# A change to a kernel

A Trainium2 kernel in Tile for eight cores. Each change is traced through the code before it is run; then its result is given, and at the end why.

## The inputs

The reference program's inputs, by name, type and shape, before any split over the cores:

~~~text
L0_attn_query: bfloat16 [4, 1024, 128]
L0_attn_Wq: bfloat16 [128, 128]
L0_attn_bq: bfloat16 [128]
L0_attn_Wk: bfloat16 [128, 128]
L0_attn_bk: bfloat16 [128]
L0_attn_Wv: bfloat16 [128, 128]
L0_attn_bv: bfloat16 [128]
L0_attn_Wo: bfloat16 [128, 128]
L0_attn_bo: bfloat16 [128]
L0_ffn_Wr: bfloat16 [128, 64]
L0_ffn_br: bfloat16 [64]
L0_ffn_Wup: bfloat16 [64, 128, 32]
L0_ffn_bup: bfloat16 [64, 32]
L0_ffn_Wgate: bfloat16 [64, 128, 32]
L0_ffn_bgate: bfloat16 [64, 32]
L0_ffn_Wdown: bfloat16 [64, 32, 128]
L0_ffn_bdown: bfloat16 [64, 128]
L0_c: bfloat16 [4, 128]
L0_wmod: bfloat16 [128, 768]
~~~

## The kernel

This version passes the check below. Parts that the changes do not touch are left out, as marked.

~~~python
import contextlib
import ml_dtypes
import numpy as np
import concourse.bass as bass
from concourse import mybir
A = mybir.AluOpType
F = mybir.ActivationFunctionType
X = mybir.AxisListType.X
ENG = mybir.EngineType
f32 = mybir.dt.float32
bf = mybir.dt.bfloat16
f32r = mybir.dt.float32r
GROUPS = [list(range(8))]
MAGIC = 8388608.0
SCL = 1.0 / (8.0 ** 0.5 + 1e-8)
T0 = 2.0 ** np.array([-12, -10, -9, -8.25, -7.7, -7.3, -7, -6.7, -6.4, -6.1, -5.85, -5.6, -5.35, -5.05, -4.6, -3.5])
NT = 16
NACT = 5
OFFS = np.array([-32.0, 0.0, 32.0])
WIN = 16
def input_shard_spec():
    return {
        "L0_attn_query": (("core_a", "core_b"), None, None),
        "L0_c": (("core_a", "core_b"), None),
    }
def _bf(a):
    return np.ascontiguousarray(np.asarray(a, np.float64).astype(ml_dtypes.bfloat16))
def _tables():
    p = np.arange(128)
    t = np.stack([256 * sh + 2 * p + v for sh in range(2) for v in range(2)], 1)
# ... lines 31 to 48 left out
def _consts():
# ... lines 50 to 56 left out
    r = np.arange(32)
    def top(a):
        o = z(128, a.shape[1])
        o[: a.shape[0]] = a
        return o
# ... lines 62 to 70 left out
    B = (own[:, None] == own[None, :]).astype(float)
# ... lines 72 to 90 left out
    c["iota"] = np.tile(np.arange(1, WIN + 1), (128, 1))
    U = 1.0 / T0
    c["dU"] = np.tile(np.diff(U), (128, 1))
    c["nT"] = np.tile(-T0, (128, 1))
    c["offs"] = np.tile(np.concatenate([OFFS, 64 + OFFS]) - WIN / 2, (128, 1))
# ... lines 96 to 102 left out
def kernel(tc, ins, outs):
# ... lines 104 to 118 left out
    I = {k[3:]: v for k, v in ins.items()}
    xq = I["attn_query"]
    V, S_, PL, PE = nc.vector, nc.scalar, nc.gpsimd, nc.tensor
    with tc.sbuf_pool(name="cst", bufs=1) as P, tc.psum_pool(name="ps", bufs=1) as PS, tc.manual_schedule(
        engines={ENG.PE, ENG.Activation, ENG.DVE, ENG.Pool}
    ), contextlib.ExitStack() as stack:
        def T(shape, dt, name):
            return P.tile(shape, dt, name=name)
        def load(eng, src, shape, dt, name):
            t = T(shape, dt, name)
            eng.dma_start(out=t[:], in_=src)
            return t
        def ps(name, tag, shape=(128, 512), dt=f32):
            return PS.tile(list(shape), dt, name=name, tag=tag)
        def dram(a, name):
            return nc.inline_tensor(a, name=name)
        x = T([128, 8, 128], bf, "x")
# ... lines 136 to 151 left out
        C = {k: cst[:, a:b] for k, (a, b) in cviews.items()}
# ... lines 153 to 193 left out
        tj = T([128, 4], f32, "tj")
        def warm(n, tag, cols=512):
            w = ps(f"warm{nc_count[0]}", tag)
            nc_count[0] += 1
            for _ in range(n):
                PE.matmul(w[:, 0:cols], lhsT=wz[:, 0:128], rhs=wz[:, 0:cols], start=True, stop=True)
        nc_count = [0]
        def preload(func):
            S_.activation(out=tj[:, 0:1], in_=eps5[:], func=func)
        warm(30, "d")
        th = T([128, 2], f32, "th")
        S_.activation(out=th[:, 0:1], in_=cT[:], func=F.Tanh, scale=0.5)
        preload(F.Sqrt)
        def lnorm_stats(src, n, nm):
            st = T([128, n, 6], f32, nm + "st")
            for j in range(n):
# ... lines 210 to 218 left out
            return s
        def lnorm_apply(s, src, n, dst, act):
            V.reciprocal(out=s[:, 4, :], in_=s[:, 3, :])
            V.scalar_tensor_tensor(out=s[:, 7, :], in0=s[:, 5, :], scalar=-1.0, in1=s[:, 4, :], op0=A.mult, op1=A.mult)
            for j in range(n):
                if j in act:
                    S_.activation(out=dst(j), in_=src(j), func=F.Identity, scale=s[:, 4, j : j + 1], bias=s[:, 7, j : j + 1])
                else:
                    V.tensor_scalar(out=dst(j), in0=src(j), scalar1=s[:, 5, j : j + 1], scalar2=s[:, 4, j : j + 1], op0=A.subtract, op1=A.mult)
# ... lines 228 to 232 left out
        V.tensor_scalar(out=th[:, 1:2], in0=th[:, 0:1], scalar1=1.0, scalar2=0.5, op0=A.add, op1=A.mult)
        V.tensor_tensor(out=sc[:], in0=th[:, 1:2], in1=cT[:], op=A.mult)
        V.tensor_copy(sch[:], sc[:])
        V.tensor_tensor(out=scl[:], in0=sc[:], in1=sch[:], op=A.subtract)
# ... lines 237 to 244 left out
        V.tensor_tensor(out=ev[:], in0=xh[:, 0:4, :], in1=xh[:, 4:8, :], op=A.add)
        S_.copy(out=evh[:], in_=ev[:])
        V.tensor_tensor(out=od[:], in0=xh[:, 0:4, :], in1=xh[:, 4:8, :], op=A.subtract)
        S_.copy(out=odh[:], in_=od[:])
        V.tensor_tensor(out=evl[:], in0=ev[:], in1=evh[:], op=A.subtract)
        mod = T([128, 6], f32, "mod")
        V.tensor_copy(mod[:], pm[:, 0:6])
        V.tensor_tensor(out=odl[:], in0=od[:], in1=odh[:], op=A.subtract)
# ... lines 253 to 256 left out
        V.tensor_scalar(out=ca1[:], in0=mod[:, 1:2], scalar1=1.0, scalar2=None, op0=A.add)
        V.tensor_scalar(out=cb1[:], in0=mod[:, 4:5], scalar1=1.0, scalar2=None, op0=A.add)
        V.tensor_scalar(out=sa1024[:], in0=mod[:, 0:1], scalar1=1024.0, scalar2=None, op0=A.mult)
# ... lines 260 to 264 left out
        PL.tensor_scalar(out=scbh[:], in0=onesb[:], scalar1=scf[:, 0:1], scalar2=None, op0=A.mult)
        PL.tensor_scalar(out=scbl[:], in0=onesb[:], scalar1=scf[:, 1:2], scalar2=None, op0=A.mult)
# ... lines 267 to 272 left out
        PL.tensor_scalar(out=browf[:], in0=brow[:], scalar1=1024.0, scalar2=None, op0=A.mult)
        prE, prO, piE, piO = ps("prE", "a0"), ps("prO", "a1"), ps("piE", "f0"), ps("piO", "f1")
        pn = ps("pn", "c")
        E, O = slice(0, 256), slice(256, 512)
        def dft(out, l, r, col, start, stop):
            for k in range(4):
                PE.matmul(out[:, 0:256], lhsT=l[:, k, :], rhs=r[:, k, col], start=start and k == 0, stop=stop and k == 3)
# ... lines 280 to 294 left out
        acc = T([128, 8], f32, "acc")
        def evac_h(half, pr, pi, i):
            S_.activation(out=hr[:, half], in_=pr[:, 0:256], func=F.Identity, scale=ca1[:], accum_out=acc[:, i : i + 1])
            V.tensor_scalar(out=hi[:, half], in0=pi[:, 0:256], scalar1=ca1[:], scalar2=0.0, op0=A.mult, op1=A.add, accum_out=acc[:, 2 + i : 3 + i])
        evac_h(E, prE, piE, 0)
        V.tensor_scalar(out=hr[:, 0:1], in0=hr[:, 0:1], scalar1=sa1024[:], scalar2=None, op0=A.add)
        evac_h(O, prO, piO, 1)
        V.tensor_scalar(out=hr[:, 512:513], in0=pn[:, 0:1], scalar1=ca1[:], scalar2=None, op0=A.mult)
# ... lines 303 to 321 left out
        V.tensor_tensor(out=sq[:, 512:513], in0=qr[:, 512:513], in1=qr[:, 512:513], op=A.mult)
        S_.activation(out=sq[:, 256:513], in_=sq[:, 256:513], func=F.Sqrt)
        pe = ps("pe", "a0")
        pe2 = ps("pe2", "f0")
        PE.matmul(pe2[0:32, 0:1], lhsT=C["neg"][0:1, :], rhs=one_f[:, 0:1], start=True, stop=False)
        PE.matmul(pk[:, E], lhsT=wqf[:, 1, :], rhs=hr[:, E], start=True, stop=False)
# ... lines 328 to 332 left out
        PE.matmul(pny[:, 1:2], lhsT=wqf[:, 1, :], rhs=hr[:, 512:513], start=True, stop=True)
        en = T([32, 257], f32, "en")
        V.tensor_copy(en[:, 0:256], pe[0:32, 0:256])
        V.tensor_copy(en[:, 256:257], pe2[0:32, 0:1])
        ks = T([128, 513], f32, "ks")
        qk = T([128, 513], f32, "qk")
        S_.copy(out=qr[:, 0:512], in_=pq[:])
        preload(F.Exp)
        pg = ps("pg", "a1")
        for i, c0 in enumerate((256, 640)):
            PE.matmul(pg[:, i * 128 : i * 128 + 128], lhsT=scbh[:], rhs=wmod[:, c0 : c0 + 128], start=True, stop=False)
# ... lines 344 to 347 left out
        S_.activation(out=gmx[:], in_=pg[:, 0:256], func=F.Abs)
        m8 = T([32, 64], f32, "m8")
        ew = [T([32, 257], f32, "ew0"), T([32, 257], f32, "ew1")]
        cur = en
        for r in range(8):
            V.max(out=m8[:, r * 8 : r * 8 + 8], in_=cur[:])
            if r < 7:
                V.match_replace(out=ew[r % 2][:], in_to_replace=m8[:, r * 8 : r * 8 + 8], in_values=cur[:], imm_value=-1.0)
                cur = ew[r % 2]
        sums = T([128, 2, 32], f32, "sums")
        PL.tensor_tensor(out=acc[:, 4:6], in0=acc[:, 0:4].rearrange("p (a b) -> p a b", a=2)[:, :, 0], in1=acc[:, 0:4].rearrange("p (a b) -> p a b", a=2)[:, :, 1], op=A.add)
        PL.tensor_scalar(out=acc[:, 4:5], in0=acc[:, 4:5], scalar1=hr[:, 512:513], scalar2=sa1024[:], op0=A.add, op1=A.add)
        PL.tensor_scalar(out=sums[:, 0, :], in0=onesf[:, 0:32], scalar1=acc[:, 4:5], scalar2=None, op0=A.mult)
        PL.tensor_scalar(out=sums[:, 1, :], in0=onesf[:, 0:32], scalar1=acc[:, 5:6], scalar2=None, op0=A.mult)
        hds = T([32, 2, 128], f32, "hds")
        hdt = C["hdt"][0:32, :].rearrange("p (a b) -> p a b", a=2)
        PL.tensor_scalar(out=hds[:], in0=hdt, scalar1=1.0 / 513, scalar2=None, op0=A.mult)
        br4 = T([1, 4, 64], bf, "br4")
        PL.tensor_copy(br4[:], br[:].unsqueeze(1).to_broadcast([1, 4, 64]))
        PL.tensor_tensor(out=qk[:], in0=qr[:], in1=ks[:], op=A.mult)
        pv4 = ps("pv4", "d")
        PE.matmul(pv4[0:32, 256:384], lhsT=sums[:, 0, :], rhs=wqf[:, 0, :], start=True, stop=False)
# ... lines 370 to 372 left out
        vT = T([128, 4, 128], f32, "vT")
        vN = T([1, 128], f32, "vN")
        pv = ps("pv", "b")
        for ck in range(4):
# ... lines 377 to 380 left out
        S_.copy(out=vb[:], in_=pv4[0:32, 256:512].rearrange("p (a b) -> p a b", a=2))
        S_.copy(out=vN[:], in_=pv4[0:1, 0:128])
        S_.copy(out=vT[:].rearrange("p a b -> p (a b)"), in_=pv[:])
        eq = T([32, 2, 2, 128], bf, "eq")
        for c in (1, 0):
            for hh in range(2):
                PL.tensor_tensor(out=eq[:, c, hh, :], in0=hds[:, hh, :], in1=vb[:, c, :], op=A.mult)
        wog = T([128, 128], bf, "wog")
        bog = T([1, 2, 128], bf, "bog")
        for i in range(2):
            sl = slice(i * 128, i * 128 + 128)
            PL.tensor_scalar(out=gsg[:, sl], in0=gs_[:, sl], scalar1=0.0, scalar2=2.0, op0=A.is_ge, op1=A.mult)
            PL.tensor_scalar(out=gsg[:, sl], in0=gsg[:, sl], scalar1=-1.0, scalar2=None, op0=A.add)
            PL.tensor_scalar(out=gmx[:, sl], in0=gmx[:, sl], scalar1=0.25, scalar2=None, op0=A.max)
            PL.tensor_tensor(out=gg[:, sl], in0=gsg[:, sl], in1=gmx[:, sl], op=A.mult)
            if i == 0:
                PL.tensor_tensor(
                    out=bog[:],
                    in0=bo[:].unsqueeze(1).to_broadcast([1, 2, 128]),
                    in1=gg[0:1, 0:128].unsqueeze(1).to_broadcast([1, 2, 128]),
                    op=A.mult,
                )
                PL.tensor_tensor(out=wog[:], in0=wqkv[:, 3, :], in1=gg[:, 0:128], op=A.mult)
        psc = ps("psc", "f0")
        PE.matmul(psc[0:32, 0:256], lhsT=C["hdE"], rhs=qk[:, E], start=True, stop=False)
        PE.matmul(psc[0:32, 0:256], lhsT=C["hdO"], rhs=qk[:, O], start=False, stop=True)
        PE.matmul(psc[0:32, 256:257], lhsT=C["hdE"], rhs=qk[:, 512:513], start=True, stop=True)
        um = T([32, 257], bf, "um")
        ex = T([32, 257], bf, "ex")
        pxs = [ps("pxA", "e"), None]
        def px_base(u):
            sl = slice(2 * u, 2 * u + 2)
            PE.matmul(pxs[u][:, 0:256], lhsT=identb, rhs=xo[:, sl, :].rearrange("p a b -> p (a b)"), start=True, stop=False)
            PE.matmul(pxs[u][:, 0:256], lhsT=one, rhs=bog[:].rearrange("p a b -> p (a b)"), start=False, stop=False)
        warm(7, "a1")
        pab = ps("pab", "c")
        PE.matmul(pab[0:32, 0:64], lhsT=C["SA"][0:32, :], rhs=m8[:], start=True, stop=True)
        PE.matmul(pab[0:32, 64:128], lhsT=C["SB"][0:32, :], rhs=m8[:], start=True, stop=True)
        warm(5, "a1")
        mb = T([32, 128], f32, "mb")
        wm = T([32, 65], f32, "wm")
        mx = T([32, 8], f32, "mx")
        V.tensor_copy(mb[:], pab[0:32, 0:128])
        V.tensor_tensor(out=wm[:, 0:63], in0=mb[:, 0:63], in1=mb[:, 126:63:-1], op=A.min)
        V.tensor_copy(wm[:, 63:65], mb[:].rearrange("p (a b) -> p a b", a=2)[:, :, 63])
        V.tensor_reduce(out=mx[:, 0:1], in_=wm[:], axis=X, op=A.max)
        V.tensor_scalar(out=mx[:, 0:1], in0=mx[:, 0:1], scalar1=1.0 - 2.0 ** -21, scalar2=None, op0=A.mult)
        V.tensor_scalar(out=um[:], in0=en[:], scalar1=mx[:, 0:1], scalar2=None, op0=A.is_lt)
        scm = T([32, 257], f32, "scm")
        V.scalar_tensor_tensor(out=scm[:], in0=um[:], scalar=-1e30, in1=psc[0:32, 0:257], op0=A.mult, op1=A.add)
        V.tensor_reduce(out=mx[:, 1:2], in_=scm[:], axis=X, op=A.max)
        chunks = [(0, 0), (1, 0), (0, 1), (1, 1)]
        pu = ps("pu", "a1")
        puy = ps("puy", "d")
        for i, (ck, hh) in enumerate(chunks):
            PE.matmul(puy[:, i * 128 : i * 128 + 128], lhsT=um[:, ck * 128 : ck * 128 + 128], rhs=eq[:, 1, hh, :], start=True, stop=True)
        for i, (ck, hh) in enumerate(chunks):
            PE.matmul(pu[:, i * 128 : i * 128 + 128], lhsT=um[:, ck * 128 : ck * 128 + 128], rhs=eq[:, 0, hh, :], start=True, stop=True)
        oib = T([128, 512], bf, "oib")
        pus = T([128, 512], bf, "pus")
        n4 = T([1, 2, 128], bf, "n4")
        S_.copy(out=oib[:], in_=puy[:])
        psw = ps("psw", "c")
        PE.matmul(psw[0:32, 0:1], lhsT=C["SW"][0:32, :], rhs=mx[:, 1:2], start=True, stop=True)
        px_base(0)
        pn4 = ps("pn4", "f0")
        PE.matmul(pn4[0:1, 0:128], lhsT=um[:, 256:257], rhs=eq[:, 0, 0, :], start=True, stop=True)
        V.tensor_scalar(out=mx[:, 2:3], in0=psw[0:32, 0:1], scalar1=mx[:, 1:2], scalar2=-SCL, op0=A.max, op1=A.mult)
        S_.activation(out=ex[:], in_=scm[:], func=F.Exp, scale=SCL, bias=mx[:, 2:3], accum_out=mx[:, 3:4])
        V.tensor_copy(pus[:], pu[:])
        V.tensor_copy(n4[:, 0, :], pn4[0:1, 0:128])
        pev = [ps("pevA", "f1"), ps("pevB", "b")]
        def irfft(l, i, start=False, stop=False):
            for u in range(2):
                PE.matmul(pev[u][:, 0:256], lhsT=l, rhs=(nyq[:, u * 256 : u * 256 + 256] if i < 0 else inv[:, i, u * 256 : u * 256 + 256]), start=start, stop=stop)
        for i in range(4):
            irfft(oib[:, i * 128 : i * 128 + 128], 4 + i, start=(i == 0))
        pxs[1] = ps("pxB", "d")
        px_base(1)
        psm = ps("psm", "c")
        PE.matmul(psm[0:32, 0:1], lhsT=C["SS"][0:32, :], rhs=mx[:, 3:4], start=True, stop=True)
        V.reciprocal(out=mx[:, 4:5], in_=psm[0:32, 0:1])
        hdn = T([32, 2, 128], bf, "hdn")
        V.tensor_scalar(out=hdn[:], in0=hdt, scalar1=mx[:, 4:5], scalar2=None, op0=A.mult)
        preload(F.Sqrt)
        irfft(pus[:, 0:128], 0)
        irfft(pus[:, 128:256], 1)
        pa = ps("pa", "a0")
        for i, (ck, hh) in enumerate(chunks):
            PE.matmul(pa[:, i * 128 : i * 128 + 128], lhsT=ex[:, ck * 128 : ck * 128 + 128], rhs=hdn[:, hh, :], start=True, stop=True)
        PE.matmul(pn4[0:1, 128:256], lhsT=ex[:, 256:257], rhs=hdn[:, 0, :], start=True, stop=True)
        irfft(pus[:, 256:384], 2)
        irfft(pus[:, 384:512], 3)
        irfft(n4[:, 0, :], -1)
        orb = T([128, 512], bf, "orb")
        vTf = vT[:].rearrange("p a b -> p (a b)")
        V.tensor_tensor(out=orb[:, 0:256], in0=vTf[:, 0:256], in1=pa[:, 0:256], op=A.mult)
        V.tensor_tensor(out=orb[:, 256:512], in0=vTf[:, 256:512], in1=pa[:, 256:512], op=A.mult)
        V.tensor_tensor(out=n4[:, 1, :], in0=vN[:], in1=pn4[0:1, 128:256], op=A.mult)
        for i in range(4):
            irfft(orb[:, i * 128 : i * 128 + 128], i)
        irfft(n4[:, 1, :], -1, stop=True)
        ot = [T([128, 256], bf, "otA"), T([128, 256], bf, "otB")]
        V.tensor_copy(ot[0][:], pev[0][:, 0:256])
        S_.copy(out=ot[1][:], in_=pev[1][:, 0:256])
        for u in range(2):
            for v in range(2):
                sl = slice(v * 128, v * 128 + 128)
                PE.matmul(pxs[u][:, sl], lhsT=ot[u][:, sl], rhs=wog[:], start=False, stop=(v == 1))
        xh2 = [T([128, 2, 128], f32, "xh2A"), T([128, 2, 128], f32, "xh2B")]
        slot = lambda j: pxs[j // 2][:, (j % 2) * 128 : (j % 2) * 128 + 128]
        s2 = lnorm_stats(slot, 4, "l2")
        lnorm_apply(s2, slot, 4, lambda j: xh2[j // 2][:, j % 2, :], (2, 3))
        pl = ps("pl", "c")
        PE.matmul(pl[:, 0:256], lhsT=one, rhs=br4[:].rearrange("p a b -> p (a b)"), start=True, stop=False)
        warm(10, "f0")
        ph = [ps("phA", "a0"), ps("phB", "a1")]
        for j in range(4):
            PE.transpose(ph[j // 2][:, (j % 2) * 128 : (j % 2) * 128 + 128], xh2[j // 2][:, j % 2, :], C["ident"])
        h2b = T([128, 512], bf, "h2b")
        V.tensor_scalar(out=h2b[:, 0:256], in0=ph[0][:, 0:256], scalar1=cb1[:], scalar2=sb, op0=A.mult, op1=A.add)
        S_.activation(out=h2b[:, 256:512], in_=ph[1][:, 0:256], func=F.Identity, scale=cb1[:], bias=sb)
        preload(F.Exp)
        warm(2, "f0")
        for j in range(4):
            PE.matmul(pl[:, j * 64 : j * 64 + 64], lhsT=h2b[:, j * 128 : j * 128 + 128], rhs=wr[:], start=False, stop=(j == 3))
        bupf = T([128, 16], f32, "bupf")
        bgatef = T([128, 16], f32, "bgatef")
        PL.tensor_copy(bupf[:], bup[:])
        PL.tensor_copy(bgatef[:], bgate[:])
        wdg = T([128, 16, 128], bf, "wdg")
        for b in range(16):
            PL.tensor_tensor(out=wdg[:, b, :], in0=wdown[:, b, :], in1=gg[:, 128:256], op=A.mult)
        bdg = T([128, 128], bf, "bdg")
        PL.tensor_tensor(out=bdg[:], in0=bdl[:], in1=gg[:, 128:256], op=A.mult)
        w6 = T([128, 6, NT], f32, "w6")
        PL.memset(w6[:, :, NT - 1 : NT], float(1.0 / T0[0]))
        hsb = T([128, 16, 512], bf, "hsb")
        usb = T([128, 8, 512], bf, "usb")
        gsb = T([128, 8, 512], bf, "gsb")
        done = [0]
        pend = []
        ON_DVE = {0: None, 14: None}
        def ffn(n):
            for _ in range(n):
                b = done[0]
                if b >= 16:
                    return
                done[0] += 1
                pu_ = ps(f"pup{b}", "a0" if b % 2 == 0 else "a1")
                pg_ = ps(f"pgt{b}", ("b", "f1", "e")[b % 3])
                PE.matmul(pg_[:], lhsT=wz[:, 0:128], rhs=wz[:], start=True, stop=True)
                PE.matmul(pu_[:], lhsT=wup[:].rearrange("p e h -> p (e h)")[:, b::16], rhs=h2b[:], start=True, stop=True)
                PE.matmul(pg_[:], lhsT=wgate[:].rearrange("p e h -> p (e h)")[:, b::16], rhs=h2b[:], start=True, stop=True)
                S_.activation(out=usb[:, b % 8, :], in_=pu_[:], func=F.Silu, bias=bupf[:, b : b + 1])
                if b in ON_DVE:
                    ON_DVE[b] = lambda b=b, pg_=pg_: V.scalar_tensor_tensor(
                        out=hsb[:, b, :], in0=pg_[:], scalar=bgatef[:, b : b + 1], in1=usb[:, b % 8, :], op0=A.add, op1=A.mult
                    )
                    continue
                S_.activation(out=gsb[:, b % 8, :], in_=pg_[:], func=F.Identity, bias=bgatef[:, b : b + 1])
                pend.append(b)
        def flush(n):
            for _ in range(n):
                if pend:
                    b = pend.pop(0)
                    PL.tensor_tensor(out=hsb[:, b, :], in0=gsb[:, b % 8, :], in1=usb[:, b % 8, :], op=A.mult)
        rm = T([128, 3, 4], f32, "rm")
        lg = T([128, 4, 64], f32, "lg")
        ex2 = T([128, 4, 64], f32, "ex2")
        plv = pl[:, 0:256].rearrange("p (a b) -> p a b", a=4)
        V.tensor_reduce(out=rm[:, 0, :], in_=plv, axis=X, op=A.max)
        V.tensor_tensor(out=lg[:], in0=plv, in1=rm[:, 0, :].unsqueeze(2).to_broadcast([128, 4, 64]), op=A.subtract)
        S_.activation(out=ex2[:], in_=lg[:], func=F.Exp)
        preload(F.Silu)
        x1 = [T([128, 256], f32, "x1A"), T([128, 256], f32, "x1B")]
        V.tensor_copy(x1[0][:], pxs[0][:, 0:256])
        V.tensor_reduce(out=rm[:, 1, :], in_=ex2[:], axis=X, op=A.add)
        V.reciprocal(out=rm[:, 2, :], in_=rm[:, 1, :])
        rs = T([128, 2, 64, 2], f32, "rs")
        V.tensor_tensor(
            out=rs[:].rearrange("p v e u -> p u v e"),
            in0=ex2[:].rearrange("p (u v) e -> p u v e", u=2),
            in1=rm[:, 2, :].rearrange("p (u v) -> p u v", u=2).unsqueeze(3).to_broadcast([128, 2, 2, 64]),
            op=A.mult,
        )
        rsf = rs[:].rearrange("p v e u -> p (v e u)")
        prt = ps("prt", "f0")
        for v in range(2):
            PE.transpose(prt[:, v * 128 : v * 128 + 128], rsf[:, v * 128 : v * 128 + 128], C["ident"])
        mine = T([128, 256], f32, "mine")
        a0 = T([128, 8, NT], bf, "a0")
        D = T([128, 256], f32, "D")
        a2 = T([128, 8, 3], f32, "a2")
        ally = [T([128, 8, 256], bf, f"ally{u}") for u in range(2)]
        cc = stack.enter_context(
            tc.collective(replica_groups=GROUPS, shared_outs=[a0[:], D[:], a2[:], ally[0][:], ally[1][:]], sems=5)
        )
        cmp = T([128, NT, 256], bf, "cmp")
        pc0 = ps("pc0", "c")
        for j in range(NT - NACT):
            V.tensor_scalar(out=cmp[:, j, :], in0=rsf, scalar1=float(np.float32(T0[j])), scalar2=None, op0=A.is_ge)
        for j in range(NT - NACT, NT):
            S_.activation(out=cmp[:, j, :], in_=rsf, func=F.Sign, bias=C["nT"][:, j : j + 1])
        ffn(2)
        order = []
        for i in range(NT - NACT):
            order.append(i)
            if i % 2 == 1 and len([o for o in order if o >= NT - NACT]) < NACT:
                order.append(NT - NACT + i // 2)
        for j in order:
            act = j >= NT - NACT
            for v in range(2):
                PE.matmul(pc0[:, j : j + 1], lhsT=cmp[:, j, v * 128 : v * 128 + 128], rhs=(halfb if act else onesb)[:, 0:1], start=(v == 0), stop=(v == 1 and not act))
            if act:
                PE.matmul(pc0[:, j : j + 1], lhsT=c128[:], rhs=one[:, 0:1], start=False, stop=True)
        c0 = T([128, NT], bf, "c0")
        V.tensor_copy(c0[:], pc0[:, 0:NT])
        def gather(d, src, i):
            cc.remote_dma_broadcast_einops(d[:], src, remote_sem=cc.sems[i], repeat="R p f -> S p R f")
            cc.wait_inc(cc.sems[i], 16, acquire=[d[:]])
        gather(a0, c0[:], 0)
        V.tensor_copy(mine[:], prt[:, 0:256])
        V.tensor_copy(x1[1][:], pxs[1][:, 0:256])
        cc.remote_dma_broadcast_einops(D[:], mine[:], remote_sem=cc.sems[1], rearrange="R (S p) f -> S (R p) f")
        cc.wait_inc(cc.sems[1], 16, acquire=[D[:]])
        flush(1)
        pn0 = ps("pn0", "f0")
        a0f = a0[:].rearrange("p a b -> p (a b)")
        PE.matmul(pn0[:, 0:128], lhsT=onesb[:], rhs=a0f, start=True, stop=True)
        PE.matmul(pn0[:, 128:256], lhsT=so[:], rhs=a0f, start=True, stop=True)
        ON_DVE[0]()
        ffn(5)
        flush(5)
        NC = T([128, 2, NT], f32, "NC")
        V.tensor_reduce(out=NC[:], in_=pn0[:, 0:256].rearrange("p (q a b) -> p q b a", q=2, a=8), axis=X, op=A.add)
        M1 = NT - 1
        df = T([128, M1], f32, "df")
        rd = T([128, 2, M1], f32, "rd")
        w0 = T([128, 2, M1], f32, "w0")
        ce = T([128, 8], f32, "ce")
        V.scalar_tensor_tensor(out=rd[:], in0=NC[:, :, 0:M1], scalar=1e-3, in1=NC[:, :, 1:NT], op0=A.add, op1=A.subtract)
        V.reciprocal(out=rd[:, 0, :], in_=rd[:, 0, :])
        V.scalar_tensor_tensor(out=w0[:, 0, :], in0=NC[:, 0, 0:M1], scalar=-65536.0, in1=rd[:, 0, :], op0=A.add, op1=A.mult)
        V.tensor_tensor(out=df[:], in0=NC[:, 1, 0:M1], in1=NC[:, 1, 1:NT], op=A.subtract)
        V.tensor_scalar(out=w0[:, 0, :], in0=w0[:, 0, :], scalar1=0.0, scalar2=1.0, op0=A.max, op1=A.min)
        V.reciprocal(out=rd[:, 1, :], in_=rd[:, 1, :])
        V.scalar_tensor_tensor(out=w0[:, 1, :], in0=w0[:, 0, :], scalar=1.0, in1=df[:], op0=A.mult, op1=A.mult, accum_out=ce[:, 0:1])
        V.tensor_tensor(out=rd[:, 1, :], in0=rd[:, 1, :], in1=C["dU"], op=A.mult)
        kx = T([128, 3], f32, "kx")
        k64 = kx[:, 2:3]
        V.tensor_scalar(out=ce[:, 1:2], in0=NC[:, 1, 0:1], scalar1=ce[:, 0:1], scalar2=-31.9, op0=A.subtract, op1=A.add)
        V.tensor_scalar(out=ce[:, 1:2], in0=ce[:, 1:2], scalar1=2.0 ** 29, scalar2=None, op0=A.add)
        V.tensor_scalar(out=k64, in0=ce[:, 1:2], scalar1=-(2.0 ** 29), scalar2=None, op0=A.add)
        r6 = T([128, 6], f32, "r6")
        V.tensor_scalar(out=r6[:], in0=C["offs"], scalar1=k64, scalar2=None, op0=A.add)
        bc = lambda a: a.unsqueeze(1).to_broadcast([128, 6, M1])
        V.tensor_tensor(out=w6[:, :, 0:M1], in0=bc(NC[:, 1, 0:M1]), in1=r6[:].unsqueeze(2).to_broadcast([128, 6, M1]), op=A.subtract)
        V.tensor_tensor(out=w6[:, :, 0:M1], in0=w6[:, :, 0:M1], in1=bc(rd[:, 1, :]), op=A.mult)
        V.scalar_tensor_tensor(out=w6[:, :, 0:M1], in0=w6[:, :, 0:M1], scalar=0.0, in1=bc(C["dU"]), op0=A.min, op1=A.max)
        u6 = T([128, 6], f32, "u6")
        t6 = T([128, 6], f32, "t6")
        V.tensor_reduce(out=u6[:], in_=w6[:], axis=X, op=A.add)
        V.reciprocal(out=t6[:], in_=u6[:])
        t6v = t6[:].rearrange("p (w o) -> p w o", w=2)
        tau = T([128, 2], f32, "tau")
# ... lines 647 to 651 left out
        junk = T([128, 2, 256], bf, "junk")
        def count(at=None):
            for w_ in range(2):
                V.tensor_scalar(
                    out=junk[:, w_, :], in0=D[:], scalar1=(at or (lambda q: tau[:, q : q + 1]))(w_), scalar2=0.0, op0=A.is_ge, op1=A.add, accum_out=cw[:, w_ : w_ + 1]
                )
        zr = T([128, 4], f32, "zr")
        lo = zr[:, 1:2]
        V.tensor_scalar(out=zr[:, 3:4], in0=k64, scalar1=0.5, scalar2=2.0, op0=A.is_lt, op1=A.mult)
        NEWTON = 2
        for it in range(NEWTON):
            count((lambda q: t6[:, 3 * q + 1 : 3 * q + 2]) if it == 0 else None)
            pcw = ps(f"pcw{it}", "c" if it % 2 else "f0")
            PE.matmul(pcw[:, 0:2], lhsT=C["B"], rhs=cw[:, 0:2], start=True, stop=True)
            ffn((2, 3)[it])
            flush((2, 3)[it])
            if it == 0:
                V.tensor_tensor(out=sl_[:], in0=t6v[:, :, 0], in1=t6v[:, :, 2], op=A.subtract)
                V.tensor_scalar(out=zr[:, 2:3], in0=k64, scalar1=63.5 * 64, scalar2=-1e6, op0=A.is_ge, op1=A.mult)
                V.tensor_scalar(out=sl_[:], in0=sl_[:], scalar1=1.0 / (OFFS[2] - OFFS[0]), scalar2=None, op0=A.mult)
                V.tensor_tensor(out=zr[:, 0:1], in0=zr[:, 3:4], in1=C["pm"][:, 0:1], op=A.mult)
                V.tensor_tensor(out=tgs[:], in0=tg, in1=sl_[:], op=A.mult)
                V.tensor_tensor(out=zr[:, 2:3], in0=zr[:, 2:3], in1=C["pm"][:, 1:2], op=A.mult)
                V.tensor_tensor(out=bb[:], in0=t6v[:, :, 1], in1=tgs[:], op=A.subtract)
            else:
                V.tensor_tensor(out=bb[:], in0=tau[:], in1=tgs[:], op=A.subtract)
                V.tensor_scalar(out=lo, in0=zr[:, 0:1], scalar1=-0.5, scalar2=1.0, op0=A.mult, op1=A.add)
                V.scalar_tensor_tensor(out=ce[:, 3:4], in0=C["pm"][:, 1:2], scalar=64.0, in1=k64, op0=A.mult, op1=A.add)
            for w_ in range(2):
                V.tensor_scalar(
                    out=tau[:, w_ : w_ + 1], in0=pcw[:, w_ : w_ + 1], scalar1=sl_[:, w_ : w_ + 1], scalar2=bb[:, w_ : w_ + 1], op0=A.mult, op1=A.add
                )
        V.tensor_tensor(out=tau[:, 0:1], in0=tau[:, 0:1], in1=zr[:, 3:4], op=A.max)
        wv = T([128, 2, 256], f32, "wv")
        c8 = T([128, 2, 8], f32, "c8")
        for w_ in (1, 0):
            V.scalar_tensor_tensor(
                out=wv[:, w_, :], in0=D[:], scalar=tau[:, w_ : w_ + 1], in1=D[:], op0=A.is_lt, op1=A.mult, accum_out=cw[:, 2 + w_ : 3 + w_]
            )
        cx = T([128, 2, 16, 8], f32, "cx")
        pcx = ps("pcx", "f0")
        for i, w_ in enumerate((1, 0)):
            V.max(out=c8[:, w_, :], in_=wv[:, w_, :])
            V.tensor_scalar(
                out=junk[:, w_, :], in0=D[:], scalar1=tau[:, w_ : w_ + 1], scalar2=0.0, op0=A.is_ge, op1=A.add, accum_out=cw[:, w_ : w_ + 1]
            )
            V.tensor_tensor(
                out=cx[:, w_],
                in0=c8[:, w_, :].unsqueeze(1).to_broadcast([128, 16, 8]),
                in1=C["cm"].unsqueeze(2).to_broadcast([128, 16, 8]),
                op=A.mult,
            )
            PE.matmul(pcx[:, 0:128], lhsT=C["B0" if w_ == 0 else "B1"], rhs=cx[:, w_, :, :].rearrange("p b c -> p (b c)"), start=(i == 0), stop=(i == 1))
        pcw = ps("pcwf", "c")
        PE.matmul(pcw[:, 0:4], lhsT=C["B"], rhs=cw[:], start=True, stop=True)
        ffn(2)
        s16 = T([128, 16], f32, "s16")
        mr = T([128, 128], f32, "mr")
        V.max(out=s16[:, 0:8], in_=pcx[:, 0:128])
        V.match_replace(out=mr[:], in_to_replace=s16[:, 0:8], in_values=pcx[:, 0:128], imm_value=0.0)
        V.max(out=s16[:, 8:16], in_=mr[:])
        j2 = T([128, 2, 16], f32, "j2")
        V.scalar_tensor_tensor(out=j2[:, 0, 0:2], in0=pcw[:, 0:2], scalar=1.0, in1=C["pm"], op0=A.mult, op1=A.mult, accum_out=ce[:, 4:5])
        V.scalar_tensor_tensor(out=j2[:, 1, 0:2], in0=pcw[:, 2:4], scalar=-1.0, in1=C["pm"], op0=A.mult, op1=A.mult, accum_out=ce[:, 5:6])
        V.tensor_scalar(out=ce[:, 4:5], in0=ce[:, 4:5], scalar1=-1.0, scalar2=ce[:, 3:4], op0=A.mult, op1=A.add)
        V.tensor_scalar(out=ce[:, 4:5], in0=ce[:, 4:5], scalar1=lo, scalar2=float(WIN), op0=A.max, op1=A.min)
        V.scalar_tensor_tensor(out=j2[:, 0, :], in0=C["iota"], scalar=ce[:, 4:5], in1=s16[:], op0=A.is_equal, op1=A.mult, accum_out=ce[:, 6:7])
        V.scalar_tensor_tensor(out=j2[:, 1, :], in0=C["iota"], scalar=ce[:, 4:5], in1=s16[:], op0=A.is_le, op1=A.mult, accum_out=ce[:, 7:8])
        V.tensor_scalar(out=kx[:, 1:2], in0=ce[:, 6:7], scalar1=1.0 - 2.0 ** -20, scalar2=zr[:, 0:1], op0=A.mult, op1=A.add)
        V.tensor_scalar(out=kx[:, 0:1], in0=ce[:, 7:8], scalar1=ce[:, 5:6], scalar2=zr[:, 2:3], op0=A.add, op1=A.add)
        ffn(1)
        gather(a2, kx[:], 2)
        flush(16)
        ON_DVE[14]()
        pX = ps("pX", "f0")
        for i, (l, c) in enumerate((("upg", 0), ("up0", 1), ("up1", 1))):
            PE.matmul(pX[:, i * 8 : i * 8 + 8], lhsT=C[l], rhs=a2[:, :, c], start=True, stop=True)
        eg = T([128, 8, 8], f32, "eg")
        V.tensor_tensor(out=eg[:], in0=a2[:, :, 0].unsqueeze(2).to_broadcast([128, 8, 8]), in1=C["oh"].unsqueeze(1).to_broadcast([128, 8, 8]), op=A.mult)
        pG = ps("pG", "c")
        PE.matmul(pG[:, 64:72], lhsT=C["K0"], rhs=a2[:, :, 2], start=True, stop=True)
        PE.matmul(pG[:, 0:64], lhsT=onesf[:], rhs=eg[:].rearrange("p a b -> p (a b)"), start=True, stop=True)
        ffn(16)
        flush(16)
        Y = T([128, 3, 8], f32, "Y")
        ym = T([128, 3], f32, "ym")
        rk = T([128, 8], f32, "rk")
        V.tensor_tensor(out=Y[:], in0=pX[:, 0:24].rearrange("p (v s) -> p v s", v=3), in1=C["Sm"].unsqueeze(1).to_broadcast([128, 3, 8]), op=A.mult)
        V.tensor_reduce(out=ym[:], in_=Y[:], axis=X, op=A.add)
        V.tensor_reduce(out=rk[:, 0:1], in_=pG[:, 64:72], axis=X, op=A.add)
        gt = T([128, 64], f32, "gt")
        V.tensor_scalar(out=gt[:], in0=pG[:, 0:64], scalar1=ym[:, 0:1], scalar2=0.0, op0=A.is_gt, op1=A.add, accum_out=rk[:, 2:3])
        V.tensor_scalar(out=rk[:, 1:2], in0=rk[:, 0:1], scalar1=-1.0 / 64, scalar2=1023.5, op0=A.mult, op1=A.add)
        V.tensor_scalar(out=rk[:, 3:4], in0=rk[:, 2:3], scalar1=rk[:, 1:2], scalar2=ym[:, 1:2], op0=A.is_gt, op1=A.mult)
        V.tensor_tensor(out=rk[:, 4:5], in0=rk[:, 3:4], in1=ym[:, 2:3], op=A.max)
        fsT = T([128, 256], bf, "fsT")
        V.scalar_tensor_tensor(out=fsT[:], in0=mine[:], scalar=rk[:, 4:5], in1=mine[:], op0=A.is_ge, op1=A.mult)
        pfs = [ps("pfA", "a0"), ps("pfB", "a1")]
        pden = ps("pden", "c")
        fs2 = [T([128, 256], bf, "fs2A"), T([128, 256], bf, "fs2B")]
# ... lines 752 to 758 left out
        G = [(0, 4), (4, 8), (8, 11), (11, 13)]
        PG = [(13, 14), (14, 15), (15, 16)]
        ov = outs[0].rearrange("b (u s p v) d -> u b p s (v d)", u=2, s=2, v=2)
        hf = [{}, {}]
        pys = [ps("pyA", "b"), ps("pyB", "f1")]
        def weigh(eng, u, a, b):
            t = T([128, b - a, 256], bf, f"hf{u}_{a}")
            eng.tensor_tensor(
                out=t[:], in0=hsb[:, a:b, u * 256 : u * 256 + 256], in1=fs2[u][:].unsqueeze(1).to_broadcast([128, b - a, 256]), op=A.mult
            )
            for q in range(a, b):
                hf[u][q] = t[:, q - a, :]
        def down(u):
            py = pys[u]
            PE.matmul(py[:, 0:256], lhsT=wz[:, 0:128], rhs=wz[:, 0:256], start=True, stop=False)
            for v in range(2):
                PE.matmul(py[:, v * 128 : v * 128 + 128], lhsT=fs2[u][:, v * 128 : v * 128 + 128], rhs=bdg[:], start=False, stop=False)
            for b in range(16):
                for v in range(2):
                    PE.matmul(py[:, v * 128 : v * 128 + 128], lhsT=hf[u][b][:, v * 128 : v * 128 + 128], rhs=wdg[:, b, :], start=False, stop=(b == 15 and v == 1))
        yb = [T([128, 256], bf, "ybA"), T([128, 256], bf, "ybB")]
        def final(u):
            for v in range(2):
                sl = slice(v * 128, v * 128 + 128)
                V.scalar_tensor_tensor(
                    out=yb[u][:, sl], in0=pys[u][:, sl], scalar=den[:, 1, 2 * v + u : 2 * v + u + 1], in1=x1[u][:, sl], op0=A.mult, op1=A.add
                )
        for u in range(2):
            for a, b in PG:
                weigh(PL, u, a, b)
        for a, b in G:
            weigh(V, 0, a, b)
        V.tensor_scalar(out=den[:, 0, :], in0=pden[:, 0:4], scalar1=1e-6, scalar2=None, op0=A.add)
        V.reciprocal(out=den[:, 1, :], in_=den[:, 0, :])
        for a, b in G[:2]:
            weigh(V, 1, a, b)
# ... lines 795 to 800 left out
        for u in range(2):
            gather(ally[u], yb[u][:], 3 + u)
            for b in range(4):
                (nc.sync if b % 2 == 0 else nc.scalar).dma_start(out=ov[u][b], in_=ally[u][:, 2 * b : 2 * b + 2, :])
~~~

## The check

Each version is built for the chip and then run in the instruction-level simulator with its race detector on. The run must end, and the outputs must be finite and agree with the reference within bounds. A version can fail by a data race, a semaphore race, a deadlock, NaN or inf, wrong values, a read of memory that it has not written, or a refusal by the build. The simulator fills memory that was never written with NaN and refuses most reads of bytes that still belong to an earlier tile. Tile gives a tile its slot at its first write; tiles of one tag take their slots in the order in which the code first writes them, while other ready work may be reordered; a deadlock over slots is found when the kernel is built.

## Change 1, to the kernel above

~~~diff
--- before.py
+++ after.py
@@ -413,19 +413,17 @@
             PE.matmul(pxs[u][:, 0:256], lhsT=identb, rhs=xo[:, sl, :].rearrange("p a b -> p (a b)"), start=True, stop=False)
             PE.matmul(pxs[u][:, 0:256], lhsT=one, rhs=bog[:].rearrange("p a b -> p (a b)"), start=False, stop=False)
         warm(7, "a1")
-        pab = ps("pab", "c")
-        PE.matmul(pab[0:32, 0:64], lhsT=C["SA"][0:32, :], rhs=m8[:], start=True, stop=True)
-        PE.matmul(pab[0:32, 64:128], lhsT=C["SB"][0:32, :], rhs=m8[:], start=True, stop=True)
-        warm(5, "a1")
-        mb = T([32, 128], f32, "mb")
-        wm = T([32, 65], f32, "wm")
+        pc = ps("pcmix", "c")
+        pab, psw, psm, pn4 = pc[0:32, 0:65], pc[0:32, 66:67], pc[0:32, 68:69], pc[0:1, 128:384]
+        PE.matmul(pab[:, 1:65], lhsT=C["SW"][0:32, :], rhs=m8[:], start=True, stop=True)
+        px_base(0)
+        warm(4, "a1")
+        wm = T([32, 64], f32, "wm")
         mx = T([32, 8], f32, "mx")
-        V.tensor_copy(mb[:], pab[0:32, 0:128])
-        V.tensor_tensor(out=wm[:, 0:63], in0=mb[:, 0:63], in1=mb[:, 126:63:-1], op=A.min)
-        V.tensor_copy(wm[:, 63:65], mb[:].rearrange("p (a b) -> p a b", a=2)[:, :, 63])
+        V.tensor_tensor(out=wm[:, 0:63], in0=m8[:, 0:63], in1=pab[:, 63:0:-1], op=A.min)
+        V.tensor_tensor(out=wm[:, 63:64], in0=m8[:, 63:64], in1=pab[:, 64:65], op=A.max)
         V.tensor_reduce(out=mx[:, 0:1], in_=wm[:], axis=X, op=A.max)
-        V.tensor_scalar(out=mx[:, 0:1], in0=mx[:, 0:1], scalar1=1.0 - 2.0 ** -21, scalar2=None, op0=A.mult)
-        V.tensor_scalar(out=um[:], in0=en[:], scalar1=mx[:, 0:1], scalar2=None, op0=A.is_lt)
+        V.tensor_scalar(out=um[:], in0=en[:], scalar1=1.0 + 2.0 ** -21, scalar2=mx[:, 0:1], op0=A.mult, op1=A.is_lt)
         scm = T([32, 257], f32, "scm")
         V.scalar_tensor_tensor(out=scm[:], in0=um[:], scalar=-1e30, in1=psc[0:32, 0:257], op0=A.mult, op1=A.add)
         V.tensor_reduce(out=mx[:, 1:2], in_=scm[:], axis=X, op=A.max)
@@ -440,35 +438,33 @@
         pus = T([128, 512], bf, "pus")
         n4 = T([1, 2, 128], bf, "n4")
         S_.copy(out=oib[:], in_=puy[:])
-        psw = ps("psw", "c")
-        PE.matmul(psw[0:32, 0:1], lhsT=C["SW"][0:32, :], rhs=mx[:, 1:2], start=True, stop=True)
-        px_base(0)
-        pn4 = ps("pn4", "f0")
-        PE.matmul(pn4[0:1, 0:128], lhsT=um[:, 256:257], rhs=eq[:, 0, 0, :], start=True, stop=True)
-        V.tensor_scalar(out=mx[:, 2:3], in0=psw[0:32, 0:1], scalar1=mx[:, 1:2], scalar2=-SCL, op0=A.max, op1=A.mult)
+        PE.matmul(psw, lhsT=C["SW"][0:32, :], rhs=mx[:, 1:2], start=True, stop=True)
+        pxs[1] = ps("pxB", "f0")
+        px_base(1)
+        PE.matmul(pn4[:, 0:128], lhsT=um[:, 256:257], rhs=eq[:, 0, 0, :], start=True, stop=True)
+        V.tensor_scalar(out=mx[:, 2:3], in0=psw, scalar1=mx[:, 1:2], scalar2=-SCL, op0=A.max, op1=A.mult)
         S_.activation(out=ex[:], in_=scm[:], func=F.Exp, scale=SCL, bias=mx[:, 2:3], accum_out=mx[:, 3:4])
         V.tensor_copy(pus[:], pu[:])
-        V.tensor_copy(n4[:, 0, :], pn4[0:1, 0:128])
+        V.tensor_copy(n4[:, 0, :], pn4[:, 0:128])
         pev = [ps("pevA", "f1"), ps("pevB", "b")]
         def irfft(l, i, start=False, stop=False):
             for u in range(2):
                 PE.matmul(pev[u][:, 0:256], lhsT=l, rhs=(nyq[:, u * 256 : u * 256 + 256] if i < 0 else inv[:, i, u * 256 : u * 256 + 256]), start=start, stop=stop)
-        for i in range(4):
+        for i in range(2):
             irfft(oib[:, i * 128 : i * 128 + 128], 4 + i, start=(i == 0))
-        pxs[1] = ps("pxB", "d")
-        px_base(1)
-        psm = ps("psm", "c")
-        PE.matmul(psm[0:32, 0:1], lhsT=C["SS"][0:32, :], rhs=mx[:, 3:4], start=True, stop=True)
-        V.reciprocal(out=mx[:, 4:5], in_=psm[0:32, 0:1])
+        PE.matmul(psm, lhsT=C["SS"][0:32, :], rhs=mx[:, 3:4], start=True, stop=True)
+        V.reciprocal(out=mx[:, 4:5], in_=psm)
         hdn = T([32, 2, 128], bf, "hdn")
         V.tensor_scalar(out=hdn[:], in0=hdt, scalar1=mx[:, 4:5], scalar2=None, op0=A.mult)
         preload(F.Sqrt)
+        for i in range(2, 4):
+            irfft(oib[:, i * 128 : i * 128 + 128], 4 + i)
         irfft(pus[:, 0:128], 0)
-        irfft(pus[:, 128:256], 1)
         pa = ps("pa", "a0")
         for i, (ck, hh) in enumerate(chunks):
             PE.matmul(pa[:, i * 128 : i * 128 + 128], lhsT=ex[:, ck * 128 : ck * 128 + 128], rhs=hdn[:, hh, :], start=True, stop=True)
-        PE.matmul(pn4[0:1, 128:256], lhsT=ex[:, 256:257], rhs=hdn[:, 0, :], start=True, stop=True)
+        PE.matmul(pn4[:, 128:256], lhsT=ex[:, 256:257], rhs=hdn[:, 0, :], start=True, stop=True)
+        irfft(pus[:, 128:256], 1)
         irfft(pus[:, 256:384], 2)
         irfft(pus[:, 384:512], 3)
         irfft(n4[:, 0, :], -1)
@@ -476,7 +472,7 @@
         vTf = vT[:].rearrange("p a b -> p (a b)")
         V.tensor_tensor(out=orb[:, 0:256], in0=vTf[:, 0:256], in1=pa[:, 0:256], op=A.mult)
         V.tensor_tensor(out=orb[:, 256:512], in0=vTf[:, 256:512], in1=pa[:, 256:512], op=A.mult)
-        V.tensor_tensor(out=n4[:, 1, :], in0=vN[:], in1=pn4[0:1, 128:256], op=A.mult)
+        V.tensor_tensor(out=n4[:, 1, :], in0=vN[:], in1=pn4[:, 128:256], op=A.mult)
         for i in range(4):
             irfft(orb[:, i * 128 : i * 128 + 128], i)
         irfft(n4[:, 1, :], -1, stop=True)
@@ -493,7 +489,7 @@
         lnorm_apply(s2, slot, 4, lambda j: xh2[j // 2][:, j % 2, :], (2, 3))
         pl = ps("pl", "c")
         PE.matmul(pl[:, 0:256], lhsT=one, rhs=br4[:].rearrange("p a b -> p (a b)"), start=True, stop=False)
-        warm(10, "f0")
+        warm(10, "d")
         ph = [ps("phA", "a0"), ps("phB", "a1")]
         for j in range(4):
             PE.transpose(ph[j // 2][:, (j % 2) * 128 : (j % 2) * 128 + 128], xh2[j // 2][:, j % 2, :], C["ident"])
@@ -501,7 +497,7 @@
         V.tensor_scalar(out=h2b[:, 0:256], in0=ph[0][:, 0:256], scalar1=cb1[:], scalar2=sb, op0=A.mult, op1=A.add)
         S_.activation(out=h2b[:, 256:512], in_=ph[1][:, 0:256], func=F.Identity, scale=cb1[:], bias=sb)
         preload(F.Exp)
-        warm(2, "f0")
+        warm(2, "d")
         for j in range(4):
             PE.matmul(pl[:, j * 64 : j * 64 + 64], lhsT=h2b[:, j * 128 : j * 128 + 128], rhs=wr[:], start=False, stop=(j == 3))
         bupf = T([128, 16], f32, "bupf")
@@ -520,8 +516,9 @@
         gsb = T([128, 8, 512], bf, "gsb")
         done = [0]
         pend = []
-        ON_DVE = {0: None, 14: None}
-        def ffn(n):
+        ON_DVE = {9: None, 14: None}
+        fps = {}
+        def ffn_pe(n):
             for _ in range(n):
                 b = done[0]
                 if b >= 16:
@@ -532,6 +529,10 @@
                 PE.matmul(pg_[:], lhsT=wz[:, 0:128], rhs=wz[:], start=True, stop=True)
                 PE.matmul(pu_[:], lhsT=wup[:].rearrange("p e h -> p (e h)")[:, b::16], rhs=h2b[:], start=True, stop=True)
                 PE.matmul(pg_[:], lhsT=wgate[:].rearrange("p e h -> p (e h)")[:, b::16], rhs=h2b[:], start=True, stop=True)
+                fps[b] = (pu_, pg_)
+        def ffn_act():
+            for b in sorted(fps):
+                pu_, pg_ = fps.pop(b)
                 S_.activation(out=usb[:, b % 8, :], in_=pu_[:], func=F.Silu, bias=bupf[:, b : b + 1])
                 if b in ON_DVE:
                     ON_DVE[b] = lambda b=b, pg_=pg_: V.scalar_tensor_tensor(
@@ -540,11 +541,16 @@
                     continue
                 S_.activation(out=gsb[:, b % 8, :], in_=pg_[:], func=F.Identity, bias=bgatef[:, b : b + 1])
                 pend.append(b)
+        def ffn(n):
+            for _ in range(n):
+                ffn_pe(1)
+                ffn_act()
         def flush(n):
             for _ in range(n):
                 if pend:
                     b = pend.pop(0)
                     PL.tensor_tensor(out=hsb[:, b, :], in0=gsb[:, b % 8, :], in1=usb[:, b % 8, :], op=A.mult)
+        ffn_pe(2)
         rm = T([128, 3, 4], f32, "rm")
         lg = T([128, 4, 64], f32, "lg")
         ex2 = T([128, 4, 64], f32, "ex2")
@@ -565,7 +571,7 @@
             op=A.mult,
         )
         rsf = rs[:].rearrange("p v e u -> p (v e u)")
-        prt = ps("prt", "f0")
+        prt = ps("prt", "d")
         for v in range(2):
             PE.transpose(prt[:, v * 128 : v * 128 + 128], rsf[:, v * 128 : v * 128 + 128], C["ident"])
         mine = T([128, 256], f32, "mine")
@@ -579,10 +585,10 @@
         cmp = T([128, NT, 256], bf, "cmp")
         pc0 = ps("pc0", "c")
         for j in range(NT - NACT):
-            V.tensor_scalar(out=cmp[:, j, :], in0=rsf, scalar1=float(np.float32(T0[j])), scalar2=None, op0=A.is_ge)
+            (PL if j in (NT - NACT - 2, NT - NACT - 1) else V).tensor_scalar(out=cmp[:, j, :], in0=rsf, scalar1=float(np.float32(T0[j])), scalar2=None, op0=A.is_ge)
         for j in range(NT - NACT, NT):
             S_.activation(out=cmp[:, j, :], in_=rsf, func=F.Sign, bias=C["nT"][:, j : j + 1])
-        ffn(2)
+        ffn_act()
         order = []
         for i in range(NT - NACT):
             order.append(i)
@@ -601,16 +607,15 @@
             cc.wait_inc(cc.sems[i], 16, acquire=[d[:]])
         gather(a0, c0[:], 0)
         V.tensor_copy(mine[:], prt[:, 0:256])
-        V.tensor_copy(x1[1][:], pxs[1][:, 0:256])
         cc.remote_dma_broadcast_einops(D[:], mine[:], remote_sem=cc.sems[1], rearrange="R (S p) f -> S (R p) f")
         cc.wait_inc(cc.sems[1], 16, acquire=[D[:]])
-        flush(1)
-        pn0 = ps("pn0", "f0")
+        ffn(1)
+        flush(2)
+        pn0 = ps("pn0", "d")
         a0f = a0[:].rearrange("p a b -> p (a b)")
         PE.matmul(pn0[:, 0:128], lhsT=onesb[:], rhs=a0f, start=True, stop=True)
         PE.matmul(pn0[:, 128:256], lhsT=so[:], rhs=a0f, start=True, stop=True)
-        ON_DVE[0]()
-        ffn(5)
+        ffn(4)
         flush(5)
         NC = T([128, 2, NT], f32, "NC")
         V.tensor_reduce(out=NC[:], in_=pn0[:, 0:256].rearrange("p (q a b) -> p q b a", q=2, a=8), axis=X, op=A.add)
@@ -661,7 +666,7 @@
         NEWTON = 2
         for it in range(NEWTON):
             count((lambda q: t6[:, 3 * q + 1 : 3 * q + 2]) if it == 0 else None)
-            pcw = ps(f"pcw{it}", "c" if it % 2 else "f0")
+            pcw = ps(f"pcw{it}", "c" if it % 2 else "d")
             PE.matmul(pcw[:, 0:2], lhsT=C["B"], rhs=cw[:, 0:2], start=True, stop=True)
             ffn((2, 3)[it])
             flush((2, 3)[it])
@@ -675,6 +680,7 @@
                 V.tensor_tensor(out=bb[:], in0=t6v[:, :, 1], in1=tgs[:], op=A.subtract)
             else:
                 V.tensor_tensor(out=bb[:], in0=tau[:], in1=tgs[:], op=A.subtract)
+                V.tensor_copy(x1[1][:, 0:128], pxs[1][:, 0:128])
                 V.tensor_scalar(out=lo, in0=zr[:, 0:1], scalar1=-0.5, scalar2=1.0, op0=A.mult, op1=A.add)
                 V.scalar_tensor_tensor(out=ce[:, 3:4], in0=C["pm"][:, 1:2], scalar=64.0, in1=k64, op0=A.mult, op1=A.add)
             for w_ in range(2):
@@ -689,7 +695,7 @@
                 out=wv[:, w_, :], in0=D[:], scalar=tau[:, w_ : w_ + 1], in1=D[:], op0=A.is_lt, op1=A.mult, accum_out=cw[:, 2 + w_ : 3 + w_]
             )
         cx = T([128, 2, 16, 8], f32, "cx")
-        pcx = ps("pcx", "f0")
+        pcx = ps("pcx", "d")
         for i, w_ in enumerate((1, 0)):
             V.max(out=c8[:, w_, :], in_=wv[:, w_, :])
             V.tensor_scalar(
@@ -702,9 +708,11 @@
                 op=A.mult,
             )
             PE.matmul(pcx[:, 0:128], lhsT=C["B0" if w_ == 0 else "B1"], rhs=cx[:, w_, :, :].rearrange("p b c -> p (b c)"), start=(i == 0), stop=(i == 1))
+        V.tensor_copy(x1[1][:, 128:256], pxs[1][:, 128:256])
         pcw = ps("pcwf", "c")
         PE.matmul(pcw[:, 0:4], lhsT=C["B"], rhs=cw[:], start=True, stop=True)
         ffn(2)
+        ON_DVE[9]()
         s16 = T([128, 16], f32, "s16")
         mr = T([128, 128], f32, "mr")
         V.max(out=s16[:, 0:8], in_=pcx[:, 0:128])
@@ -722,8 +730,7 @@
         ffn(1)
         gather(a2, kx[:], 2)
         flush(16)
-        ON_DVE[14]()
-        pX = ps("pX", "f0")
+        pX = ps("pX", "d")
         for i, (l, c) in enumerate((("upg", 0), ("up0", 1), ("up1", 1))):
             PE.matmul(pX[:, i * 8 : i * 8 + 8], lhsT=C[l], rhs=a2[:, :, c], start=True, stop=True)
         eg = T([128, 8, 8], f32, "eg")
@@ -733,6 +740,7 @@
         PE.matmul(pG[:, 0:64], lhsT=onesf[:], rhs=eg[:].rearrange("p a b -> p (a b)"), start=True, stop=True)
         ffn(16)
         flush(16)
+        ON_DVE[14]()
         Y = T([128, 3, 8], f32, "Y")
         ym = T([128, 3], f32, "ym")
         rk = T([128, 8], f32, "rk")
~~~

### Trace

1. Hunks in diff order.
 - pab/psw/psm/pn4 become views of one tile `pcmix` (tag c): columns 0:65, 66, 68 and 128:384. SA/SB give way to SW, `mb` goes, `wm` is 64 wide, the 2^-21 margin moves to `en`, and `px_base(0)` comes earlier.
 - pxB moves from tag d to f0. irfft calls are regrouped.
 - Both `warm` calls, prt, pn0, pcw0, pcx and pX move from f0 to d.
 - ffn splits into `ffn_pe`/`ffn_act`. ON_DVE {0,14} becomes {9,14}, with both calls moved.
 - Two `cmp` columns go to PL. The x1[1] copy is halved and moved later.

2. Does the selection still find the 64th largest? Formerly `mb[:, 126:63:-1]` gave b62..b0 against a0..a62, plus a63 and b63. Now partner value b_j sits in column 1+j, and `pab[:, 63:0:-1]` is columns 63 down to 1: 63 elements, b62..b0. First pair (a0,b62), middle (a31,b31), last (a62,b0). `wm[:,63:64]` is max(a63,b63). All 64 columns are written before `V.tensor_reduce`, and columns 1..64 of pab are written by the matmul. Column 0 is never read.

3. Is SW the partner swap? Its definition is left out. The passing line takes `psw` against `mx[:, 1:2]` with `A.max`, the use of a swap. Both partners form the same symmetric set of minima.

4. Margin: `en*(1+2^-21) < mx` replaces `en < mx*(1-2^-21)`, the same to first order. The factor is exact in fp32. An element equal to the threshold is kept either way. Each new `tensor_tensor` has one PSUM input (pab) and one SBUF input (m8), which the Trainium skill's PSUM page permits.

5. Several groups in bank c with `start=True`: can one wipe another? The PSUM page says first_mm clears bits over the bank and leaves data. Every matmul there (pab, psw, two pn4 halves, psm) is a complete start/stop group, so nothing accumulates onto cleared bits.

6. Can PE write bank c while V reads it? The pn4 matmul precedes V's psw read in code and touches other columns. Tile orders same-bank accesses of two engines within a tensor, so V waits for pn4, then reads psw, and later copies pn4. The psm write waits for that copy. No PE instruction ahead of pn4 needs the psw read, so this is delay only. The closing line on this side is `V.tensor_tensor(out=n4[:, 1, :] ...)`, the last pcmix read, ahead of `pl` in c.

7. `px_base(0)` early: it reads bog, written by PL under `if i == 0`, above. Those PL inputs come from PE work already issued (pg), as does what the `eq` writes ahead of them on PL need (pv4). PE waits, with no return edge.

8. pxB in f0: psc held it, last read by `scm`. The psw matmul before `px_base(1)` already needs mx[:,1:2], derived from scm. pxB then lives until the second x1[1] half after pcx. Printed f0 uses in that span: both warms, prt, pn0, pcw0, pcx, pX. All are on d now. Lines 647–651 and 752–758 are left out; the latter follow the release.

9. Tag d: puy is read by the oib copy; the warms have no reader; prt is read by `mine` before pn0's first write; pn0 by NC before pcw0; pcw0 by tau before pcx; pcx by max and match_replace before pX. Each reader precedes the next write.

10. irfft: the first two calls use `start=(i == 0)`; i=2,3 default to start False; the last n4 call keeps stop. The sum has the same terms: oib 4, pus 4, n4, orb 4, n4. pevA and pevB own f1 and b.

11. `ffn_pe(2)` early: b=0 uses a0 and b, b=1 uses a1 and f1. phA/phB are read by the h2b lines above, pevA/pevB by the ot copies. `ffn_act` iterates a sorted list, so popping is safe. usb and gsb are written there before any flush.

12. Run the counts. b=0,1 pend; ffn(1) gives b=2; flush(2) takes 0,1. ffn(4) gives 3..6; flush(5) takes 2..6. Newton 0: 7,8, flushed. Newton 1: 9 (DVE),10,11; flush takes 10,11. ffn(2): 12,13. ffn(1): 14. flush(16) takes 12,13. ffn(16): 15, flushed. Slots b%8: b=8 overwrites slot 0 long after b=0 was flushed; b=10 overwrites slot 2 after b=2. b=9's slot 1 is not rewritten.

13. Does pgt9 block? Its tag is index 0, "b"; pgt12 is also "b", and `ffn(2)` writes pgt12 in code before `ON_DVE[9]()` reads pgt9. So PE's wz matmul into pgt12 waits for a DVE instruction later in the code. Is there a cycle? V's instructions ahead of ON_DVE[9]: tau (needs pcw1, issued by PE before ffn(3)), wv, max, cx, and the x1 copy (pxB, long done). ON_DVE[9] itself needs pgt9 and usb slot 1, from PE and S_ work of ffn(3). None needs pgt12 or anything behind it on PE.

14. The scalar side of that wait: Silu 12 waits for pup12, and its predecessors on S_ (b=9..11) need only PE and PL work from earlier in the code. PL's flushes there need 10 and 11. So V reaches ON_DVE[9], frees "b", and PE goes on. `s16`, after it on V, needs pcx, which PE issued before pgt12. So this is a stall and not a ring.

15. ON_DVE[14] moved after ffn(16): pgt14 is tag e. b=15 uses a1 and b; pys use b and f1. Nothing claims e before the call. hsb 14 is read later by `weigh(PL...)`.

16. ffn(1) before pn0: b=2 needs e, released by the x1[0] copy above, and a0, released by Silu 0 after the Signs. Neither depends on pn0.

17. PL `cmp` j=9,10: rsf and cmp are in SBUF, as the GPSIMD rule demands; `is_ge` on PL is elsewhere in the kernel. PE reads all 16 columns after their writers, by Tile's dependency. Both x1[1] halves, 0:128 and 128:256, are written before `final`.

18. Weighing: no certain fault was found. The riskiest access is pgt12's write to slot "b" with pgt9's reader later in code, closed by `ON_DVE[9]()` depending only on work ahead of that write. A smaller risk is the unseen SW table. The forecast is a pass; a slot deadlock would be the likeliest failure.

Verdict before the run: it passes the check (chance of passing: 77 in 100).

### Result

The version passed the check.

## Why change 1 passed

A near version deadlocked:

~~~text
concourse.bass_interp.DeadlockException: Deadlock detected!
Tile warm3_598 (needed by I-599, InstMatmult from kernel.py::199) is waiting for a slot of tag 'f0' of pool 'ps' (bufs=1); all of that tag's slots are held by pxB_514.
If the tiles on a line above must be live at the same time, raise bufs= for their tag or give some of them another tag.
Core 0, ins I-600, InstMatmult from kernel.py::199 deadlocked waiting for instruction I-599, InstMatmult from kernel.py::199 to start in instruction I-600
Core 0, ins I-601, InstMatmult from kernel.py::199 deadlocked waiting for instruction I-600, InstMatmult from kernel.py::199 to start in instruction I-601
[cut]
~~~

From that version to this one:

~~~diff
--- before.py
+++ after.py
@@ -490,5 +490,5 @@
         pl = ps("pl", "c")
         PE.matmul(pl[:, 0:256], lhsT=one, rhs=br4[:].rearrange("p a b -> p (a b)"), start=True, stop=False)
-        warm(10, "f0")
+        warm(10, "d")
         ph = [ps("phA", "a0"), ps("phB", "a1")]
         for j in range(4):
@@ -498,5 +498,5 @@
         S_.activation(out=h2b[:, 256:512], in_=ph[1][:, 0:256], func=F.Identity, scale=cb1[:], bias=sb)
         preload(F.Exp)
-        warm(2, "f0")
+        warm(2, "d")
         for j in range(4):
             PE.matmul(pl[:, j * 64 : j * 64 + 64], lhsT=h2b[:, j * 128 : j * 128 + 128], rhs=wr[:], start=False, stop=(j == 3))
@@ -572,5 +572,5 @@
         )
         rsf = rs[:].rearrange("p v e u -> p (v e u)")
-        prt = ps("prt", "f0")
+        prt = ps("prt", "d")
         for v in range(2):
             PE.transpose(prt[:, v * 128 : v * 128 + 128], rsf[:, v * 128 : v * 128 + 128], C["ident"])
@@ -612,5 +612,5 @@
         ffn(1)
         flush(2)
-        pn0 = ps("pn0", "f0")
+        pn0 = ps("pn0", "d")
         a0f = a0[:].rearrange("p a b -> p (a b)")
         PE.matmul(pn0[:, 0:128], lhsT=onesb[:], rhs=a0f, start=True, stop=True)
@@ -667,5 +667,5 @@
         for it in range(NEWTON):
             count((lambda q: t6[:, 3 * q + 1 : 3 * q + 2]) if it == 0 else None)
-            pcw = ps(f"pcw{it}", "c" if it % 2 else "f0")
+            pcw = ps(f"pcw{it}", "c" if it % 2 else "d")
             PE.matmul(pcw[:, 0:2], lhsT=C["B"], rhs=cw[:, 0:2], start=True, stop=True)
             ffn((2, 3)[it])
@@ -696,5 +696,5 @@
             )
         cx = T([128, 2, 16, 8], f32, "cx")
-        pcx = ps("pcx", "f0")
+        pcx = ps("pcx", "d")
         for i, w_ in enumerate((1, 0)):
             V.max(out=c8[:, w_, :], in_=wv[:, w_, :])
@@ -731,5 +731,5 @@
         gather(a2, kx[:], 2)
         flush(16)
-        pX = ps("pX", "f0")
+        pX = ps("pX", "d")
         for i, (l, c) in enumerate((("upg", 0), ("up0", 1), ("up1", 1))):
             PE.matmul(pX[:, i * 8 : i * 8 + 8], lhsT=C[l], rhs=a2[:, :, c], start=True, stop=True)
~~~

The place most easily broken was the slot of `pxs[1] = ps("pxB", "f0")`. The change delays its last read to `V.tensor_copy(x1[1][:, 128:256], pxs[1][:, 128:256])`, after the `pcx` loop. A later tile of tag f0 gets no slot before that, since `PS` has `bufs=1`.

The near version kept `warm(10, "f0")`. Its message says that `warm3_598`, needed by I-599, waits for tag f0, "held by pxB_514", and that I-600 and I-601 wait behind. Counted over the printed `warm` calls, warm3 is that `warm(10, …)`. The other half of the ring is cut; likely it is this: PE stands at the warm matmul, so the `ph` transposes behind it never run, V stops at `h2b`, and the `x1[1]` copies behind that on V never free pxB.

This version writes `warm(10, "d")`, `warm(2, "d")`, `ps("prt", "d")`, `ps("pn0", "d")`, `pcw0` and `ps("pcx", "d")`, all first written before pxB's last read. Tag d is free, because `S_.copy(out=oib[:], in_=puy[:])` ends puy, the warm tiles there have no reader, and each other later tile there is read before the next is written.

The deciding rule, that a tile waits for its tag's slot, comes from the message. Before the change pxB had d and these had f0.

On a chip. No chip run of this version is shown, and a pass in the simulator leaves that open.

The trace in hindsight. Step 8 decided it, with step 9: it follows pxB to its last read and finds the other printed uses moved to d.

One false step: 8, "Printed f0 uses in that span: both warms, prt, pn0, pcw0, pcx, pX". The pX matmuls come after the second `x1[1]` half, so six of the seven lie in the span.

Step 18 names pgt12 as the riskiest access; its argument holds, but the near version broke at pxB.

Step 3 rested on the unseen SW table, and step 8 left lines 647–651 and 752–758 unread. The pass settles both for this check, and shows that the pgt12 wait of steps 13 and 14 makes no ring.

To carry over. When a change moves a tile to another tag of a one-buffer pool or delays its last read, list every tile of that tag first written after that tile's own first write and before that read, and check that no engine must pass one of those writes to reach the read.
